# A change to a kernel

A Trainium2 kernel in raw Bass for eight cores. Each change is traced through the code before it is run; then its result is given, and at the end why.

## The reference

~~~python
import numpy as np
import jax
import jax.numpy as jnp
def _softmax(x, axis=-1):
    return jax.nn.softmax(x, axis=axis)
def _gelu(x):
    return jax.nn.gelu(x, approximate=True)
def _silu(x):
    return jax.nn.silu(x)
def _sigmoid(x):
    return jax.nn.sigmoid(x)
def _layernorm(x, axis=-1, eps=1e-5):
    m = jnp.mean(x, axis=axis, keepdims=True)
    v = jnp.var(x, axis=axis, keepdims=True)
    return (x - m) / jnp.sqrt(v + eps)
def _scatter_add(tgt, idx, src, axis=0):
    return tgt.at[idx].add(src)
def _segment_sum(src, seg, n):
    return jax.ops.segment_sum(src, seg, n)
kernel_name = 'mk_adaln_d1_jaxref_1024_7e81a6'
def setup_inputs(seed: int = 0):
    np.random.seed(seed)
    _w = jnp.asarray
    def _L0_attn_setup():
        import jax, jax.numpy as jnp
        import numpy as np
        K_HEADS = 16
        key = jax.random.key(seed)
        k1, k2 = jax.random.split(key)
        z = jax.random.normal(k1, (2, 2048, 1024), dtype=jnp.float32)
        W_qkv = jax.random.normal(k2, (3072, 1024), dtype=jnp.float32) * (1.0 / np.sqrt(1024))
        return {'z': z, 'W_qkv': W_qkv}
    _L0_attn_in = _L0_attn_setup()
    def _L0_ffn_setup():
        import jax, jax.numpy as jnp
        import numpy as np
        HIDDEN = 1024
        INNER = 4096
        def _weight_quant(w):
            scale = 1.0 / jnp.clip(jnp.mean(jnp.abs(w)), 1e-05)
            wq = jnp.clip(jnp.round(w * scale), -1.0, 1.0) / scale
            return w + jax.lax.stop_gradient(wq - w)
        def _act_quant(x):
            scale = 127.0 / jnp.clip(jnp.max(jnp.abs(x), axis=-1, keepdims=True), 1e-05)
            xq = jnp.clip(jnp.round(x * scale), -128.0, 127.0) / scale
            return x + jax.lax.stop_gradient(xq - x)
        def _bitlinear(x, w):
            return jnp.einsum('bsi,oi->bso', _act_quant(x), _weight_quant(w))
        key = jax.random.key(seed)
        k0, k1, k2, k3 = jax.random.split(key, 4)
        x = jax.random.normal(k0, (4, 2048, HIDDEN), dtype=jnp.float32)
        w_gate = jax.random.normal(k1, (INNER, HIDDEN), dtype=jnp.float32) / np.sqrt(HIDDEN)
        w_up = jax.random.normal(k2, (INNER, HIDDEN), dtype=jnp.float32) / np.sqrt(HIDDEN)
        w_down = jax.random.normal(k3, (HIDDEN, INNER), dtype=jnp.float32) / np.sqrt(INNER)
        return {'x': x, 'w_gate': w_gate, 'w_up': w_up, 'w_down': w_down}
    _L0_ffn_in = _L0_ffn_setup()
    _L0_c = _w((lambda *s: np.random.randn(*s).astype(np.float32) * 0.05)(8, 1024))
    _L0_wmod = _w((lambda *s: np.random.randn(*s).astype(np.float32) * 0.05)(1024, 6 * 1024) * (1024 ** -0.5))
    _d = {
        "L0_attn_z": _L0_attn_in["z"],
        "L0_attn_W_qkv": _L0_attn_in["W_qkv"],
        "L0_ffn_w_gate": _L0_ffn_in["w_gate"],
        "L0_ffn_w_up": _L0_ffn_in["w_up"],
        "L0_ffn_w_down": _L0_ffn_in["w_down"],
        "L0_c": _L0_c,
        "L0_wmod": _L0_wmod,
    }
    _x0 = _d["L0_attn_z"]
    _d["L0_attn_z"] = jax.random.normal(jax.random.fold_in(jax.random.key(seed), 1), (8, 2048, 1024), dtype=_x0.dtype)
    del _x0
    return _d
def reference(L0_attn_z, L0_attn_W_qkv, L0_ffn_w_gate, L0_ffn_w_up, L0_ffn_w_down, L0_c, L0_wmod):
    def _L0_attn_ref(z, W_qkv):
        import jax, jax.numpy as jnp
        import numpy as np
        K_HEADS = 16
        b, n, D = z.shape
        k = K_HEADS
        Dh = D // k
        qkv = jnp.einsum('bnd,ed->bne', z, W_qkv)
        qkv = qkv.reshape(b, n, k, 3, Dh).transpose(3, 0, 2, 1, 4)
        q, kk, v = (qkv[0], qkv[1], qkv[2])
        scale = 1.0 / jnp.sqrt(jnp.asarray(Dh, dtype=z.dtype))
        scores = jnp.einsum('bhnd,bhmd->bhnm', q, kk) * scale
        A = jax.nn.softmax(scores, axis=-1)
        out = jnp.einsum('bhnm,bhmd->bhnd', A, v)
        return out.transpose(0, 2, 1, 3).reshape(b, n, D)
    def _L0_ffn_ref(x, w_gate, w_up, w_down):
        import jax, jax.numpy as jnp
        import numpy as np
        HIDDEN = 1024
        INNER = 4096
        def _weight_quant(w):
            scale = 1.0 / jnp.clip(jnp.mean(jnp.abs(w)), 1e-05)
            wq = jnp.clip(jnp.round(w * scale), -1.0, 1.0) / scale
            return w + jax.lax.stop_gradient(wq - w)
        def _act_quant(x):
            scale = 127.0 / jnp.clip(jnp.max(jnp.abs(x), axis=-1, keepdims=True), 1e-05)
            xq = jnp.clip(jnp.round(x * scale), -128.0, 127.0) / scale
            return x + jax.lax.stop_gradient(xq - x)
        def _bitlinear(x, w):
            return jnp.einsum('bsi,oi->bso', _act_quant(x), _weight_quant(w))
        gate = jax.nn.silu(_bitlinear(x, w_gate))
        up = _bitlinear(x, w_up)
        return _bitlinear(gate * up, w_down)
    x = L0_attn_z
    mod = (_silu(L0_c) @ L0_wmod).reshape(L0_c.shape[0], 6, 1, -1)
    sa, ca, ga, sb, cb, gb = (mod[:, 0], mod[:, 1], mod[:, 2], mod[:, 3], mod[:, 4], mod[:, 5])
    ga = (2 * (ga >= 0) - 1) * jnp.maximum(jnp.abs(ga), 0.25)
    gb = (2 * (gb >= 0) - 1) * jnp.maximum(jnp.abs(gb), 0.25)
    h = _layernorm(x, axis=-1) * (1 + ca) + sa
    x = x + ga * _L0_attn_ref(h, L0_attn_W_qkv)
    h = _layernorm(x, axis=-1) * (1 + cb) + sb
    x = x + gb * _L0_ffn_ref(h, L0_ffn_w_gate, L0_ffn_w_up, L0_ffn_w_down)
    return x
~~~

## The kernel

This version passes the check below. Parts that the changes do not touch are left out, as marked.

~~~python
import numpy as np
import concourse.bass as bass
import concourse.mybir as mybir
from collections import deque
from concourse.bass_utils import run_bass_kernel_spmd
F32 = mybir.dt.float32
BF16 = mybir.dt.bfloat16
I32 = mybir.dt.int32
FP8 = mybir.dt.float8e4
AF = mybir.ActivationFunctionType
ALU = mybir.AluOpType
AX = mybir.AxisListType.X
D, T, NH, DH, NI = 1024, 2048, 16, 64, 4096
NP = NH // 2
NDB = D // 128
RND = 1.5 * 2.0 ** 23
EPS = 1e-5
ROOT = float(127 << 22)
TOP = 320.0
NPT = 8
class Lane:
    def __init__(self, nc, eng, name):
        self.e = eng
        self.sem = nc.alloc_semaphore("done_" + name)
        self.n = 0
        self.seen = {}
    def did(self, ins):
        ins.then_inc(self.sem, 1)
        self.n += 1
        return (self.sem, self.n)
    def need(self, *toks):
        for tok in toks:
            if tok is None:
                continue
            sem, val = tok
            if self.seen.get(id(sem), 0) < val:
                self.e.wait_ge(sem, val)
                self.seen[id(sem)] = val
class Flow:
    def __init__(self, nc, name):
        self.sem = nc.alloc_semaphore("dma_" + name)
        self.n = 0
    def go(self, lane, out, in_, **kw):
        lane.e.dma_start(out=out, in_=in_, **kw).then_inc(self.sem, 16)
        self.n += 16
        return (self.sem, self.n)
    def tok(self):
        return (self.sem, self.n) if self.n else None
def build_nc():
    nc = bass.Bass("TRN2", target_bir_lowering=False)
    PE, V = Lane(nc, nc.tensor, "pe"), Lane(nc, nc.vector, "dve")
    S, G = Lane(nc, nc.scalar, "act"), Lane(nc, nc.gpsimd, "pool")
    Y = Lane(nc, nc.sync, "sp")
    def din(name, shape, dt=F32):
        return nc.dram_tensor(name, shape, dt, kind="ExternalInput").ap()
# ... lines 56 to 67 left out
    bswap_d = din("bswap", [128, 128], BF16)
    cst_d = din("cst", [128, 4])
    x2_d = nc.dram_tensor("x2d", [4 * NP * 128, 512], F32, kind="Internal").ap()
    td_d = nc.dram_tensor("td", [128, 32768], FP8, kind="Internal").ap()
    out_d = nc.dram_tensor("outT", [D, T], F32, kind="ExternalOutput").ap()
    base = -(-nc.sbuf_base // 32) * 32
    KB = 1024
    def at(name, kb, shape, dt):
        return nc.alloc_sbuf_tensor_at(name, shape, dt, offset=base + int(kb * KB))[:]
    ident = at("ident", 0, [128, 128], F32)
    onesf = at("ones_f", 0.5, [128, 128], F32)
    onesb = at("ones_b", 1, [128, 128], BF16)
    bswap = at("b_swap", 1.25, [128, 128], BF16)
    cst = at("cst_s", 1.5, [128, 4], F32)
    modv = at("modv", 1.53125, [128, 48], F32)
    avec = at("avec", 1.71875, [128, 8], F32)
    bvec = at("bvec", 1.75, [128, 8], F32)
    gav = at("gav", 1.78125, [128, 8], F32)
    gbv = at("gbv", 1.8125, [128, 8], F32)
    gtmp = at("gtmp", 1.84375, [128, 16], F32)
    bns = at("bns", 1.90625, [128, 4 * 12], F32)
    bnm = at("bnm", 2.09375, [128, 8], F32)
    rstd = at("rstd", 2.125, [128, 8], F32)
    macc = at("macc", 206, [128, 96], F32)
    mstat = at("mstat", 2.34375, [128, 12], F32)
    nkm = at("nkm", 2.40625, [128, 16], F32)
    m1 = at("m1", 2.5625, [128, 16], F32)
    sc1 = at("sc1", 2.625, [128, 8], F32)
    sc2 = at("sc2", 2.65625, [128, 8], F32)
    o = 3
    tg = at("tg", o, [128, 32768], FP8)
    tu = at("tu", o + 32, [128, 32768], FP8)
    xin = [at("xin%d" % i, o + 4 * i, [128, 1024], F32) for i in range(8)]
    wm = [at("wm%d" % i, o + 32 + 4 * i, [128, 1024], F32) for i in range(6)]
    cB = at("cB", o + 56, [128, 1024], F32)
# ... lines 103 to 112 left out
    PT = [at("PT%d" % i, o + 2 * i, [128, 1024], BF16) for i in range(NPT)]
# ... lines 114 to 123 left out
    yrt = at("yrt", o + 12, [128, 512], F32)
    tdo = [at("tdo%d" % i, o + 14 + i, [128, 1024], FP8) for i in range(2)]
    Dc = at("Dc", o + 16, [128, 32], F32)
    o = 67
# ... lines 128 to 136 left out
    lam = at("lam", o + 27, [128, 256], F32)
    s2B = at("s2B", o + 28, [128, 256], F32)
    gmB = [at("gmB%d" % i, o + 29 + i, [128, 256], F32) for i in range(2)]
    gup = [at("gup%d" % i, 99 + 32 * i, [128, 32 * 256], F32) for i in range(2)]
    gq = [at("gq%d" % i, 99 + 32 * i, [128, 16 * 1024], BF16) for i in range(2)]
    o = 163
    sg = [at("sg%d" % i, o + 2 * i, [128, 512], F32) for i in range(2)]
    o = 189
    vq = [at("vq%d" % i, o + 2 * i, [128, 512], F32) for i in range(2)]
    mab = at("mab", o + 4, [128, 4 * 256], F32)
    dg2 = at("dg2", o + 8, [128, 512], F32)
    mab1 = at("mab1", o + 10, [128, 256], F32)
    o = 167
    dt8 = [at("dt8%d" % i, o + 4 * i, [128, 4096], FP8) for i in range(3)]
    xo = [at("xo%d" % i, o + 12 + 2 * i, [128, 512], F32) for i in range(3)]
    ot = [at("ot%d" % i, o + 18 + 2 * i, [128, 512], F32) for i in range(2)]
    psS = nc.alloc_psum_tensor("psS", [128, 2048], F32)[:]
    psV = nc.alloc_psum_tensor("psV", [128, 1024], F32)[:]
    psA, psD = psV[:, 0:512], psV[:, 512:1024]
    psP = nc.alloc_psum_tensor("psP", [128, 1024], F32)[:]
    def bankS(i):
        return psS[:, i * 512:(i + 1) * 512]
    def bankP(i):
        return psP[:, i * 512:(i + 1) * 512]
    blk = nc.Block()
    blk.__enter__()
    f_c = Flow(nc, "const")
    for dst, src in [(cst, cst_d), (ident, identf_d), (onesf, onesf_d), (onesb, onesb_d),
                     (bswap, bswap_d)]:
        f_c.go(Y, dst, src)
    t_const = f_c.go(Y, cB, bass.AP(c_d.tensor, 0, [[0, 128], [1, D]]))
    for lane in (V, S, PE, G):
        lane.need(t_const)
    t_silc = S.did(S.e.activation(cB, cB, AF.Silu))
    f_wm = [Flow(nc, "wm%d" % i) for i in range(6)]
    wm_free = [None] * 6
    wm_tok = {}
    modt = {}
    def mod_load(k):
        b = k % 6
        Y.need(wm_free[b])
        wm_tok[k] = f_wm[b].go(Y, wm[b], wmod_d[k * 128:(k + 1) * 128, :])
    mj = {"t": None}
    def mod_dot(k):
        b = k % 6
        V.need(wm_tok[k], t_silc, mj["t"])
        t = V.did(V.e.scalar_tensor_tensor(mjunk, wm[b], 1.0, cB, ALU.mult, ALU.mult,
                                           accum_out=modv[:, k:k + 1]))
        mj["t"] = wm_free[b] = modt[k] = t
    def gate_vec(dst, col):
        src = modv[:, col:col + 8]
        tq, uq = gtmp[:, 0:8], gtmp[:, 8:16]
        V.need(modt[col + 7], gate_vec_t[0])
        a = V.did(V.e.tensor_scalar(tq, src, 0.25, None, ALU.max))
        b = V.did(V.e.tensor_scalar(uq, src, -0.25, None, ALU.min))
        c_ = V.did(V.e.tensor_scalar(dst, src, 0.0, None, ALU.is_ge))
        V.need(b)
        d_ = V.did(V.e.tensor_sub(tq, tq, uq))
        V.need(d_)
        e_ = V.did(V.e.tensor_mul(dst, dst, tq))
        V.need(e_)
        gate_vec_t[0] = V.did(V.e.tensor_add(dst, dst, uq))
        return gate_vec_t[0]
# ... lines 200 to 203 left out
    def take_bank(b=None):
        if b is None:
            b = 1 if p_one[0] else p_next[0] % 2
            p_next[0] += 1
        PE.need(p_free[b])
        return b
    jobs = deque()
    job_state = {"cur": None, "due": 0.0}
    def job(n, needs, mm, after, cost):
        jobs.append((n, needs, mm, after))
        job_state["due"] += cost
    def run_jobs(budget):
        used = 0.0
        while used < budget:
            if job_state["cur"] is None:
                if not jobs:
                    return used
                n, needs, mm, after = jobs.popleft()
                needs()
                job_state["cur"] = [n, 0, mm, after, take_bank()]
            cur = job_state["cur"]
            ins, cost = cur[2](cur[1], bankP(cur[4]))
            cur[1] += 1
            used += cost
            job_state["due"] -= cost
            if cur[1] == cur[0]:
                tok = PE.did(ins)
                p_free[cur[4]] = cur[3](bankP(cur[4]), tok)
                job_state["cur"] = None
        return used
# ... lines 234 to 237 left out
    def load_wqk(c):
        G.need(wqk_free[c % 2])
        wqk_tok[c] = f_wqk[c % 2].go(G, wqk[c % 2], wqk_d[c * 128:(c + 1) * 128, :])
    def load_wv(p):
        G.need(wv_free[0])
        wv_tok[p] = f_wv.go(G, wv, wv_d[p * 128:(p + 1) * 128, :])
    exp_tok, s_tok, av_tok = {}, {}, {}
# ... lines 245 to 248 left out
    def half(hd):
        return slice(64 * hd, 64 * hd + 64)
    def job_qk(c, w, n):
        wt = wqk[c % 2]
        if w:
            dst = [Kz[c % 2][h][half(h), n * 512:(n + 1) * 512] for h in range(2)]
            reader = s_tok.get((c - 2) * 64 + 63)
        else:
            dst = [Qz[(4 * c + n) % 3][h][half(h), :] for h in range(2)]
            reader = s_tok.get((4 * c + n - 3) * 16 + 15)
        sb = sq_n[0] % 2
        sq_n[0] += 1
        st = {}
        def needs():
            PE.need(wqk_tok[c])
        def mm(i, bank):
            return PE.e.matmul(bank, wt[:, (w * 8 + i) * 128:(w * 8 + i + 1) * 128],
                               hA[:, i * T + n * 512:i * T + (n + 1) * 512],
                               start=(i == 0), stop=(i == 7)), 1.0
        def after(bank, tok):
            wqk_free[c % 2] = tok
            V.need(tok, reader)
            V.did(V.e.tensor_copy(dst[0], bank[half(0), :]))
            t = V.did(V.e.tensor_copy(dst[1], bank[half(1), :]))
            if w:
                k_tok[(c, n)] = t
            else:
                st["q"] = t
            S.need(t, sq_free[sb])
            st["sq"] = S.did(S.e.activation(sqn[sb], bank, AF.Square))
            return st["sq"]
        job(8, needs, mm, after, 8.0)
        def needs_n():
            PE.need(st["sq"])
        def mm_n(i, bank):
            return PE.e.matmul(bank, bswap, sqn[sb], start=True, stop=True), 1.0
        def after_n(bank, tok):
            sq_free[sb] = tok
            V.need(tok)
            if w:
                t = V.did(V.e.reduce_max(nkm[:, n:n + 1], bank, axis=AX))
                if n == 3:
                    V.need(t)
                    a = V.did(V.e.reduce_max(nkm[:, 4:5], nkm[:, 0:4], axis=AX))
                    V.need(a)
                    a = V.did(V.e.tensor_scalar(nkm[:, 5:6].bitcast(I32),
# ... lines 295 to 311 left out
    def job_v(p, u):
        def needs():
            PE.need(wv_tok[p])
        def mm(i, bank):
            k, db = i // 8, i % 8
            kt = 2 * u + k
            return PE.e.matmul(bank[:, k * 256:(k + 1) * 256],
                               hA[:, db * T + kt * 128:db * T + (kt + 1) * 128],
                               wv[:, db * 256:(db + 1) * 256],
                               start=(db == 0), stop=(db == 7)), 0.5
        def after(bank, tok):
            wv_free[0] = tok
            for j in range(2):
                c = 2 * p + j
                V.need(tok, av_tok.get((c - 3) * 64 + 63), ones_tok)
                dst = Vt[c % 3][:, u * 512:(u + 1) * 512].rearrange(
                    "p (k h e) -> p k h e", k=2, h=2)[:, :, :, 0:64]
                src = bank.rearrange("p (k j h e) -> p k j h e", k=2, j=2, h=2)[:, :, j, :, :]
                t = V.did(V.e.tensor_copy(dst, src))
                v_tok[(c, u)] = t
            return t
        job(16, needs, mm, after, 8.0)
# ... lines 334 to 338 left out
    for i in range(2):
        for h in range(2):
            ones_tok = G.did(G.e.memset(Kz[i][h], 0.0))
            G.need(ones_tok)
            row = 64 * (1 - h)
            ones_tok = G.did(G.e.memset(Kz[i][h][row:row + 1, :], 1.0))
            G.need(ones_tok)
    V.need(ones_tok)
    PE.need(ones_tok)
    load_wqk(0)
    load_wv(0)
    load_wqk(1)
    f_x = [Flow(nc, "x%d" % i) for i in range(8)]
    x_tok, x_free = {}, [None] * 8
    def x_load(t):
        Y.need(x_free[t % 8])
        x_tok[t] = f_x[t % 8].go(Y, xin[t % 8], x_d[t * 128:(t + 1) * 128, :])
    for k in range(6):
        mod_load(k)
    for t in range(4):
        x_load(t)
    for k in range(6, 16):
        mod_dot(k - 6)
        mod_load(k)
    for k in range(10, 16):
        mod_dot(k)
    V.need(modt[15])
    t_avec = V.did(V.e.tensor_scalar(avec, modv[:, 8:16], 1.0, None, ALU.add))
    for t in range(4, 8):
        x_load(t)
    bankS_free = [None] * 4
    bns_t = [None]
    for n in range(4):
        xt = []
        for i in range(4):
            t = n * 4 + i
            xs = xin[t % 8]
            V.need(x_tok[t], bns_t[0])
            V.e.bn_stats(bns[:, i * 12:i * 12 + 6], xs[:, 0:512])
            a = V.did(V.e.bn_stats(bns[:, i * 12 + 6:i * 12 + 12], xs[:, 512:1024]))
            V.need(a)
            xt.append(V.did(V.e.bn_aggr(bnm[:, 2 * i:2 * i + 2], bns[:, i * 12:i * 12 + 12])))
        bns_t[0] = xt[3]
        S.need(xt[3])
        var4 = bass.AP(bnm.tensor, 1, [[8, 128], [2, 4]])
        sd = S.did(S.e.activation(rstd[:, 0:4], var4, AF.Sqrt, bias=cst[:, 0:1]))
        V.need(sd)
        rs = V.did(V.e.reciprocal(rstd[:, 4:8], rstd[:, 0:4]))
        V.need(rs)
        for i in range(4):
            t = n * 4 + i
            xt[i] = V.did(V.e.tensor_scalar(xin[t % 8], xin[t % 8], bnm[:, 2 * i:2 * i + 1],
                                            rstd[:, 4 + i:5 + i], ALU.subtract, ALU.mult))
        PE.need(xt[3])
        last = [None, None]
        for db in range(8):
            b = db % 4
            PE.need(bankS_free[b])
            for i in range(4):
                t = n * 4 + i
                ins = PE.e.transpose(bankS(b)[:, i * 128:(i + 1) * 128],
                                     xin[t % 8][:, db * 128:(db + 1) * 128], ident)
            tp = PE.did(ins)
            dst = hA[:, db * T + n * 512:db * T + (n + 1) * 512]
            if db % 2:
                S.need(tp, t_avec)
                bankS_free[b] = last[0] = S.did(S.e.activation(
                    dst, bankS(b), AF.Identity, scale=avec[:, db:db + 1], bias=modv[:, db:db + 1]))
            else:
                V.need(tp, t_avec)
                bankS_free[b] = last[1] = V.did(V.e.tensor_scalar(
                    dst, bankS(b), avec[:, db:db + 1], modv[:, db:db + 1], ALU.mult, ALU.add))
        for i in range(4):
            x_free[(n * 4 + i) % 8] = tp
        if n < 2:
            for i in range(4):
                x_load(8 + n * 4 + i)
        if n == 0:
            for k in range(16, 22):
                mod_load(k)
        PE.need(last[0], last[1])
        norm_k = job_qk(0, 1, n)
        job_v(0, 2 * n)
        norm_k()
        job_v(0, 2 * n + 1)
        run_jobs(1e9)
    job_qk(0, 0, 0)()
    run_jobs(1e9)
    f_st = [Flow(nc, "stg%d" % i) for i in range(4)]
    st_free = [None] * 4
    st_n = [0]
    tern_tok = {}
    mean_tok = [None, None, None]
    p1_last = [None]
    f_td = [Flow(nc, "tdo%d" % i) for i in range(2)]
    bg = deque()
    def piece_mean(m, k):
        src = (wg_d, wu_d, wd_d)[m]
        st = {}
        def load():
            b = st["b"] = st_n[0] % 4
            st_n[0] += 1
            Y.need(st_free[b])
            st["t"] = f_st[b].go(Y, stg[b], src[:, k * 1024:(k + 1) * 1024])
        def red():
            b = st["b"]
            V.need(st["t"])
            st_free[b] = mean_tok[m] = V.did(V.e.reduce_sum(
                macc[:, m * 32 + k:m * 32 + k + 1], stg[b], axis=AX, apply_absolute_value=True))
        return load, [red]
    def piece_tern(m, k):
        src = (wg_d, wu_d, wd_d)[m]
        st = {}
        def load():
            b = st["b"] = st_n[0] % 4
            st_n[0] += 1
            Y.need(st_free[b])
            st["t"] = f_st[b].go(Y, stg[b], src[:, k * 1024:(k + 1) * 1024])
        def p1():
            b = st["b"]
            G.need(st["t"], scale_tok[m])
            t = G.did(G.e.tensor_scalar(stg[b], stg[b], mstat[:, 4 * m + 1:4 * m + 2], RND,
                                        ALU.mult, ALU.add))
            G.need(t)
            st["p1"] = G.did(G.e.tensor_scalar(stg[b], stg[b], RND + 1.0, RND - 1.0,
                                               ALU.min, ALU.max))
# ... lines 465 to 481 left out
    def job_scale(m):
        ms = mstat[:, 4 * m:4 * m + 4]
        def needs():
            V.need(mean_tok[m])
            t = V.did(V.e.reduce_sum(ms[:, 2:3], macc[:, m * 32:(m + 1) * 32], axis=AX))
            PE.need(t)
        def mm(i, bank):
            return PE.e.matmul(bank[:, 0:1], onesf, ms[:, 2:3], start=True, stop=True), 0.5
        def after(bank, tok):
            V.need(tok)
            t = V.did(V.e.tensor_scalar(ms[:, 0:1], bank[:, 0:1], 1.0 / (NI * D), 1e-5,
                                        ALU.mult, ALU.max))
            V.need(t)
            scale_tok[m] = V.did(V.e.reciprocal(ms[:, 1:2], ms[:, 0:1]))
            return t
        jobs.appendleft((1, needs, mm, after))
        job_state["due"] += 0.5
    def piece_mod(k):
        return (lambda: mod_load(k)), [lambda: mod_dot(k)]
    def vec_b():
        V.need(modt[39])
        vb_tok[0] = V.did(V.e.tensor_scalar(bvec, modv[:, 32:40], 1.0, None, ALU.add))
# ... lines 504 to 521 left out
    def bg_tick(step, start=None):
        for _ in range(len(later)):
            when, part = later.popleft()
            if when <= step:
                part()
            else:
                later.append((when, part))
        if start and bg:
            load, parts = bg.popleft()
            load()
            for i, part in enumerate(parts):
                later.append((step + start + 3 * i, part))
    f_xr = [Flow(nc, "xr%d" % i) for i in range(2)]
    f_x2 = [Flow(nc, "x2s%d" % i) for i in range(2)]
# ... lines 536 to 540 left out
    def load_xr(g):
        c, q = g // 4, g % 4
        b = g % 2
        Y.need(f_x2[b].tok())
        xr_tok[g] = f_xr[b].go(Y, xr[b], xT_d[c * 128:(c + 1) * 128, q * 512:(q + 1) * 512])
    def emit_scores(s):
        g, kt = s // 16, s % 16
        c, q = g // 4, g % 4
        b = s % 2
        PE.need(s_free[b], k_tok[(c, kt // 4)], q_tok[(c, q)])
        for hd in range(2):
            ins = PE.e.matmul(bankS(2 * b + hd), Kz[c % 2][hd][:, kt * 128:(kt + 1) * 128],
                              Qz[g % 3][hd], start=True, stop=True)
        s_tok[s] = PE.did(ins)
    def emit_exp(s):
        b = s % 2
        S.need(s_tok[s], av_tok.get(s - NPT))
        exp_tok[s] = s_free[b] = S.did(S.e.activation(
            PT[s % NPT], psS[:, b * 1024:(b + 1) * 1024], AF.Exp, scale=0.125))
# ... lines 560 to 570 left out
        av_tok[s] = PE.did(ins)
# ... lines 572 to 596 left out
    al_tok = {}
    ln = {"x2n_free": None, "lb": [None, None], "lq": [None, None], "lam": None, "dg1": None}
    al_free = [None, None]
    def bc3(ap2, rep):
        return ap2.unsqueeze(1).broadcast_to([128, rep, ap2.shape[1]])
    def norm2_stages(g):
        q, off = g // 2, (g % 2) * 256
        st = {}
        x3 = x2n.rearrange("p (c t) -> p c t", c=8)
        def load():
            for c in range(NP):
                Y.need(x2_tok[(c, q)])
            Y.need(ln["x2n_free"], wqk_free[0], wqk_free[1])
            src = bass.AP(x2_d.tensor, q * NP * 128 * 512 + off,
                          [[512, 128], [128 * 512, NP], [1, 256]])
            st["x"] = f_x2n.go(Y, x3, src)
        def cast(j):
            def f():
                b = j % 2
                S.need(st["x"], ln["lb"][b], ln["lq"][b])
                S.e.activation(lb[b], x2n[:, j * 512:(j + 1) * 512], AF.Copy)
                st["c%d" % j] = S.did(S.e.activation(lq[b], x2n[:, j * 512:(j + 1) * 512],
                                                     AF.Square))
            return f
        def stat(j):
            def f():
                b = j % 2
                if j == 0:
                    st["b"] = take_bank(0)
                bank = bankP(st["b"])
                PE.need(st["c%d" % j])
                for k in range(2):
                    PE.e.matmul(bank[:, 0:256], onesb, lb[b][:, k * 256:(k + 1) * 256],
                                start=(j == 0 and k == 0), stop=False)
                for k in range(2):
                    ins = PE.e.matmul(bank[:, 256:512], onesb, lq[b][:, k * 256:(k + 1) * 256],
                                      start=False, stop=(j == 3 and k == 1))
                ln["lb"][b] = ln["lq"][b] = st["mm"] = PE.did(ins)
            return f
        def var():
            bank = bankP(st["b"])
            V.need(st["mm"])
            t = V.did(V.e.tensor_scalar(lmu, bank[:, 0:256], 1.0 / D, None, ALU.mult))
            V.need(t)
            t = V.did(V.e.tensor_mul(lrs, lmu, lmu))
            V.need(t)
            t = V.did(V.e.scalar_tensor_tensor(lvr, bank[:, 256:512], 1.0 / D, lrs,
                                               ALU.mult, ALU.subtract))
            p_free[st["b"]] = t
            S.need(t)
            st["sd"] = S.did(S.e.activation(lvr, lvr, AF.Sqrt, bias=cst[:, 0:1]))
        def apply1():
            V.need(st["sd"])
            t = V.did(V.e.reciprocal(lrs, lvr))
            V.need(t)
            a = V.did(V.e.tensor_mul(lmu, lmu, lrs))
            t = V.did(V.e.tensor_tensor(x3, x3, bc3(lrs, 8), ALU.mult))
            V.need(a, t)
            st["n"] = V.did(V.e.tensor_tensor(x3, x3, bc3(lmu, 8), ALU.subtract))
        def affine():
            S.need(st["n"], vb_tok[0])
            for c in range(8):
                sl = x2n[:, c * 256:(c + 1) * 256]
                t = S.did(S.e.activation(sl, sl, AF.Identity, scale=bvec[:, c:c + 1],
                                         bias=modv[:, 24 + c:25 + c]))
            st["h"] = t
        def absmax():
            V.need(st["h"], ln["lam"])
            st["am"] = V.did(V.e.tensor_reduce(lam, x2n.rearrange("p (c t) -> p t c", c=8),
                                               AX, ALU.max, apply_absolute_value=True))
        def maxT():
            b = st["b2"] = take_bank(0)
            PE.need(st["am"])
            for k in range(2):
                ins = PE.e.transpose(bankP(b)[:, k * 128:(k + 1) * 128],
                                     lam[:, k * 128:(k + 1) * 128], ident)
            ln["lam"] = tp = PE.did(ins)
            mm1 = m1[:, 2 * g:2 * g + 2]
            V.need(tp)
            t = V.did(V.e.reduce_max(mm1, bankP(b)[:, 0:256].rearrange("p (k t) -> p k t", k=2),
                                     axis=AX))
            p_free[b] = t
            V.need(t)
            t = V.did(V.e.tensor_scalar(mm1, mm1, EPS, None, ALU.max))
            V.need(t)
            t = V.did(V.e.reciprocal(sc1[:, 0:2], mm1))
            V.need(t)
            t = V.did(V.e.tensor_scalar(sc1[:, 0:2], sc1[:, 0:2], 127.0, None, ALU.mult))
            V.need(scale_tok[0])
            t = V.did(V.e.tensor_scalar(sc1[:, 2:4], mm1, mstat[:, 0:1], 1.0 / 127.0,
                                        ALU.mult, ALU.mult))
            V.need(t, ln["dg1"])
            for k in range(4):
                t = V.did(V.e.tensor_scalar(dg1[:, k * 128:(k + 1) * 128], ident,
                                            sc1[:, k:k + 1], None, ALU.mult))
            st["dg"] = t
# ... lines 693 to 737 left out
    LAST = 32 * 16
    av_due = deque(range(LAST))
    def due(s):
        return (s // 16) * 16 + 5.5 + 0.76 * (s % 16)
    side = deque()
    step = 0
    while av_due:
        s = step
        if s < LAST:
# ... lines 747 to 756 left out
            emit_exp(s)
        while av_due and due(av_due[0]) <= s and av_due[0] <= s - 2:
            emit_av(av_due.popleft())
        if s < LAST:
            run_jobs(job_state["due"] / max(1, 15 - kt))
        if s >= 31 * 16:
            if not side and (0 not in hq_tok) and not gv["done"]:
                gv["done"] = True
                p_one[0] = True
                side.extend(norm2_stages(0))
            if side:
                side.popleft()()
        bg_tick(s, 7 if (s % 16) in (0, 3, 5, 8, 11, 13) else None)
        step += 1
    while side:
        side.popleft()()
    for _ in range(30):
        bg_tick(step)
        step += 1
    run_jobs(1e9)
    gv_tok["b"] = gate_vec(gbv, 40)
    f_dt = [Flow(nc, "dt%d" % i) for i in range(3)]
    f_xo = [Flow(nc, "xo%d" % i) for i in range(3)]
    f_out = [Flow(nc, "out%d" % i) for i in range(3)]
    dt_tok, xo_tok = {}, {}
    dt_free = [None] * 3
    g_free, u_free = [None, None], [None, None]
    sg_free = [None, None]
    gup_tok = {}
    mab_tok = {}
    gq_tok = {}
    gq_free = [None, None]
    gm_tok, gm_free = {}, [None, None]
    ff = {"s2": None, "s2free": None, "vq": [None, None], "mab_free": None, "dg2": None,
          "mab1": None}
    att_end = [av_tok[LAST - 1], exp_tok[LAST - 1], st_free]
    def run_side(n):
        for _ in range(n):
            if side:
                side.popleft()()
    def emit_A(g, hook):
        gb = gup[g % 2]
        PE.need(hq_tok[g])
        if g == 0:
            PE.need(exp_tok[LAST - 1], exp_tok[LAST - 2])
        def second(i):
            b = i % 2
            V.need(st_a[i][1], st_a[i][0])
            if i == 0 and g == 0:
                V.need(av_tok[LAST - 1])
            if i == 0:
                V.need(gq_free[g % 2])
            t = V.did(V.e.tensor_tensor(gb[:, i * 512:(i + 1) * 512], sg[b], bankS(2 + b),
                                        ALU.mult))
            sg_free[b] = u_free[b] = t
            gup_tok[(g, i)] = t
            if i % 4 == 3:
                V.need(t, ff["mab_free"], f_x2[0].tok(), f_x2[1].tok())
                v = gb[:, (i - 3) * 512:(i + 1) * 512].rearrange("p (o t) -> p t o", o=8)
                mab_tok[g] = V.did(V.e.tensor_reduce(
                    mab[:, (i // 4) * 256:(i // 4 + 1) * 256], v, AX, ALU.max,
                    apply_absolute_value=True))
        st_a = {}
        for i in range(16):
            b = i % 2
            if g == 0:
                PE.need(tern_tok[(0, 2 * i + 1)], tern_tok[(1, 2 * i + 1)])
            PE.need(g_free[b])
            for o_ in range(2):
                for db in range(8):
                    w = ((2 * i + o_) * 8 + db) * 128
                    ins = PE.e.matmul(bankS(b)[:, o_ * 256:(o_ + 1) * 256], tg[:, w:w + 128],
                                      hq[g % 2][:, db * 256:(db + 1) * 256],
                                      start=(db == 0), stop=(db == 7))
            tG = PE.did(ins)
            PE.need(u_free[b])
            for o_ in range(2):
                for db in range(8):
                    w = ((2 * i + o_) * 8 + db) * 128
                    ins = PE.e.matmul(bankS(2 + b)[:, o_ * 256:(o_ + 1) * 256], tu[:, w:w + 128],
                                      hq[g % 2][:, db * 256:(db + 1) * 256],
                                      start=(db == 0), stop=(db == 7))
            tU = PE.did(ins)
            hq_free[g % 2] = tU
            V.need(tG, al_tok[g], sg_free[b])
            ty = V.did(V.e.tensor_tensor(
                sg[b].rearrange("p (o t) -> p o t", o=2),
                bankS(b).rearrange("p (o t) -> p o t", o=2), bc3(alB[g % 2], 2), ALU.mult))
            g_free[b] = al_free[g % 2] = ty
            S.need(ty)
            st_a[i] = (S.did(S.e.activation(sg[b], sg[b], AF.Silu)), tU)
            if i:
                second(i - 1)
            hook(i)
        second(15)
    def quant_stages(g):
        gb, gqb = gup[g % 2], gq[g % 2]
        st = {}
        def comb():
            V.need(mab_tok[g], ff["mab1"])
            st["m"] = ff["mab_free"] = V.did(V.e.reduce_max(
                mab1, mab.rearrange("p (j t) -> p t j", j=4), axis=AX))
        def maxT():
            b = take_bank(1)
            PE.need(st["m"])
            for k in range(2):
                ins = PE.e.transpose(bankP(b)[:, k * 128:(k + 1) * 128],
                                     mab1[:, k * 128:(k + 1) * 128], ident)
            ff["mab1"] = tp = PE.did(ins)
            V.need(tp)
            m2, s2, gm = sc2[:, 0:2], sc2[:, 2:4], sc2[:, 4:6]
            t = V.did(V.e.reduce_max(m2, bankP(b)[:, 0:256].rearrange("p (k t) -> p k t", k=2),
                                     axis=AX))
            p_free[b] = t
            V.need(t)
            t = V.did(V.e.tensor_scalar(m2, m2, EPS, None, ALU.max))
            V.need(t)
            t = V.did(V.e.reciprocal(s2, m2))
            V.need(t)
            t = V.did(V.e.tensor_scalar(s2, s2, 127.0, None, ALU.mult))
            a = V.did(V.e.tensor_mul(gm, m2, m1[:, 2 * g:2 * g + 2]))
            V.need(a, scale_tok[1], scale_tok[2])
            a = V.did(V.e.tensor_scalar(gm, gm, mstat[:, 4:5], mstat[:, 8:9], ALU.mult, ALU.mult))
            V.need(a)
            a = V.did(V.e.tensor_scalar(gm, gm, 1.0 / (127.0 * 127.0), None, ALU.mult))
            V.need(a, ff["dg2"])
            for k in range(4):
                t = V.did(V.e.tensor_scalar(dg2[:, k * 128:(k + 1) * 128], ident,
                                            sc2[:, 2 + k:3 + k], None, ALU.mult))
            st["dg"] = t
        def spread():
            b = take_bank(1)
            PE.need(st["dg"])
            for k in range(4):
                ins = PE.e.matmul(bankP(b)[:, k * 128:(k + 1) * 128], onesf,
                                  dg2[:, k * 128:(k + 1) * 128], start=True, stop=True)
            ff["dg2"] = t = PE.did(ins)
            V.need(t, gm_free[g % 2])
            st["s2"] = V.did(V.e.tensor_copy(s2B, bankP(b)[:, 0:256]))
            p_free[b] = gm_tok[g] = V.did(V.e.tensor_copy(gmB[g % 2], bankP(b)[:, 256:512]))
        def quant(i):
            def f():
                b = i % 2
                V.need(st["s2"], ff["vq"][b], f_x2[0].tok(), f_x2[1].tok())
                t = V.did(V.e.tensor_tensor(
                    vq[b].rearrange("p (o t) -> p o t", o=2),
                    gb[:, i * 512:(i + 1) * 512].rearrange("p (o t) -> p o t", o=2),
                    bc3(s2B, 2), ALU.mult))
                S.need(t)
                t = S.did(S.e.activation(vq[b], vq[b], AF.Identity, bias=cst[:, 1:2]))
                G.need(t)
                ff["vq"][b] = gq_tok[(g, i)] = G.did(G.e.tensor_scalar(
                    gqb[:, i * 1024:i * 1024 + 512], vq[b], RND, None, ALU.subtract))
            return f
        return [comb, maxT, spread] + [quant(i) for i in range(16)]
    c_n = [0]
    cp = {"fin": [None, None], "ot": [None, None]}
    def c_loads(g, dp):
        n = c_n[0]
        c_n[0] += 1
        q, off = g // 2, (g % 2) * 256
        for k in range(2):
            d = 2 * dp + k
            b = (2 * n + k) % 3
            Y.need(dt_free[b])
            if n == 0:
                Y.need(f_td[0].tok(), f_td[1].tok(), *st_free)
            dt_tok[(g, d)] = (f_dt[b].go(Y, dt8[b], td_d[:, d * 4096:(d + 1) * 4096]), b)
        b = n % 3
        Y.need(f_out[b].tok())
        src = bass.AP(x2_d.tensor, (q * NP + 2 * dp) * 128 * 512 + off,
                      [[512, 128], [128 * 512, 2], [1, 256]])
        xo_tok[(g, dp)] = (f_xo[b].go(Y, xo[b].rearrange("p (k t) -> p k t", k=2), src), b)
    def emit_C(g, hook, nxt):
        gqb = gq[g % 2]
        for dp in range(4):
            b = dp % 2
            bank = (psA, psD)[b]
            PE.need((av_free, den_free)[b][0])
            for k in range(2):
                d = 2 * dp + k
                tok, wb = dt_tok[(g, d)]
                PE.need(tok)
                for oc in range(32):
                    if k == 0 and oc % 2 == 0:
                        PE.need(gq_tok[(g, oc // 2)])
                    ins = PE.e.matmul(bank[:, k * 256:(k + 1) * 256],
                                      dt8[wb][:, oc * 128:(oc + 1) * 128],
# ... lines 945 to 968 left out
    def hook_A(i):
        run_side(2)
        if bg or later:
            bg_tick(step + 6 * hook_n[0], 5 if bg else None)
            run_jobs(1e9)
            hook_n[0] += 1
    hook_n = [0]
    def drain_side():
        while side:
            side.popleft()()
    def mixed(a, b):
        a, b = deque(a), deque(b)
        while a or b:
            if a:
                side.append(a.popleft())
            if b:
                side.append(b.popleft())
    def next_loads(g):
        def nxt(dp):
            if dp < 3:
                c_loads(g, dp + 1)
            elif g < 7:
                c_loads(g + 1, 0)
        return nxt
# ... lines 993 to 1013 left out
def kernel(L0_attn_z, L0_attn_W_qkv, L0_ffn_w_gate, L0_ffn_w_up, L0_ffn_w_down,
# ... lines 1015 to 1018 left out
    B = z.shape[0]
    ac = np.ascontiguousarray
    W = np.asarray(L0_attn_W_qkv, f32).reshape(NP, 2, 3, DH, NDB, 128)
    W = W.transpose(2, 0, 5, 4, 1, 3).reshape(3, NP, 128, NDB, 128)
    wqk = ac(np.stack([W[0], W[1]], axis=2).reshape(NP * 128, 2048))
    wv = ac(W[2].reshape(4, 2, 128, NDB, 128).transpose(0, 2, 3, 1, 4).reshape(4 * 128, 2048))
    def ffn_in(w):
        return ac(np.asarray(w, f32).reshape(32, 128, NDB, 128).transpose(3, 0, 2, 1)
                  .reshape(128, 32768))
# ... lines 1028 to 1032 left out
    shared = {
# ... lines 1034 to 1037 left out
        "cst": np.tile(np.array([[EPS, RND, -RND, 0.0]], f32), (128, 1)),
# ... lines 1039 to 1053 left out
~~~

## The check

Each version is built for the chip and then run in the instruction-level simulator with its race detector on. The run must end, and the outputs must be finite and agree with the reference within bounds. A version can fail by a data race, a semaphore race, a deadlock, NaN or inf, wrong values, a read of memory that it has not written, or a refusal by the build. The simulator fills memory that was never written with NaN and refuses most reads of bytes that still belong to an earlier tile.

## Change 1, to the kernel above

~~~diff
--- before.py
+++ after.py
@@ -87,7 +87,7 @@
     gtmp = at("gtmp", 1.84375, [128, 16], F32)
     bns = at("bns", 1.90625, [128, 4 * 12], F32)
     bnm = at("bnm", 2.09375, [128, 8], F32)
-    rstd = at("rstd", 2.125, [128, 8], F32)
+    rstd = at("rstd", 2.125, [128, 12], F32)
     macc = at("macc", 206, [128, 96], F32)
     mstat = at("mstat", 2.34375, [128, 12], F32)
     nkm = at("nkm", 2.40625, [128, 16], F32)
@@ -140,16 +140,16 @@
     gup = [at("gup%d" % i, 99 + 32 * i, [128, 32 * 256], F32) for i in range(2)]
     gq = [at("gq%d" % i, 99 + 32 * i, [128, 16 * 1024], BF16) for i in range(2)]
     o = 163
-    sg = [at("sg%d" % i, o + 2 * i, [128, 512], F32) for i in range(2)]
+    sg = [at("sg%d" % i, (o, o + 2, o + 35)[i], [128, 512], F32) for i in range(3)]
     o = 189
     vq = [at("vq%d" % i, o + 2 * i, [128, 512], F32) for i in range(2)]
-    mab = at("mab", o + 4, [128, 4 * 256], F32)
-    dg2 = at("dg2", o + 8, [128, 512], F32)
-    mab1 = at("mab1", o + 10, [128, 256], F32)
+    mab = at("mab", o + 4, [128, 512], F32)
+    mab1 = at("mab1", o + 6, [128, 256], F32)
+    dg2 = at("dg2", o + 7, [128, 512], F32)
+    ot = [at("ot%d" % i, o + 11 + 2 * i, [128, 512], F32) for i in range(2)]
     o = 167
-    dt8 = [at("dt8%d" % i, o + 4 * i, [128, 4096], FP8) for i in range(3)]
-    xo = [at("xo%d" % i, o + 12 + 2 * i, [128, 512], F32) for i in range(3)]
-    ot = [at("ot%d" % i, o + 18 + 2 * i, [128, 512], F32) for i in range(2)]
+    dt8 = [at("dt8%d" % i, o + 4 * i, [128, 4096], FP8) for i in range(4)]
+    xo = [at("xo%d" % i, o + 16 + 2 * i, [128, 512], F32) for i in range(3)]
     psS = nc.alloc_psum_tensor("psS", [128, 2048], F32)[:]
     psV = nc.alloc_psum_tensor("psV", [128, 1024], F32)[:]
     psA, psD = psV[:, 0:512], psV[:, 512:1024]
@@ -267,7 +267,7 @@
                                start=(i == 0), stop=(i == 7)), 1.0
         def after(bank, tok):
             wqk_free[c % 2] = tok
-            V.need(tok, reader)
+            V.need(tok, reader, ones_tok)
             V.did(V.e.tensor_copy(dst[0], bank[half(0), :]))
             t = V.did(V.e.tensor_copy(dst[1], bank[half(1), :]))
             if w:
@@ -343,8 +343,6 @@
             row = 64 * (1 - h)
             ones_tok = G.did(G.e.memset(Kz[i][h][row:row + 1, :], 1.0))
             G.need(ones_tok)
-    V.need(ones_tok)
-    PE.need(ones_tok)
     load_wqk(0)
     load_wv(0)
     load_wqk(1)
@@ -357,39 +355,34 @@
         mod_load(k)
     for t in range(4):
         x_load(t)
-    for k in range(6, 16):
-        mod_dot(k - 6)
-        mod_load(k)
-    for k in range(10, 16):
-        mod_dot(k)
-    V.need(modt[15])
-    t_avec = V.did(V.e.tensor_scalar(avec, modv[:, 8:16], 1.0, None, ALU.add))
-    for t in range(4, 8):
-        x_load(t)
     bankS_free = [None] * 4
     bns_t = [None]
-    for n in range(4):
-        xt = []
+    stat_t, norm_t = {}, {}
+    def stats(n):
         for i in range(4):
-            t = n * 4 + i
-            xs = xin[t % 8]
-            V.need(x_tok[t], bns_t[0])
+            xs = xin[(n * 4 + i) % 8]
+            V.need(x_tok[n * 4 + i], bns_t[0])
             V.e.bn_stats(bns[:, i * 12:i * 12 + 6], xs[:, 0:512])
             a = V.did(V.e.bn_stats(bns[:, i * 12 + 6:i * 12 + 12], xs[:, 512:1024]))
             V.need(a)
-            xt.append(V.did(V.e.bn_aggr(bnm[:, 2 * i:2 * i + 2], bns[:, i * 12:i * 12 + 12])))
-        bns_t[0] = xt[3]
-        S.need(xt[3])
+            a = V.did(V.e.bn_aggr(bnm[:, 2 * i:2 * i + 2], bns[:, i * 12:i * 12 + 12]))
+        S.need(a)
         var4 = bass.AP(bnm.tensor, 1, [[8, 128], [2, 4]])
+        mu4 = bass.AP(bnm.tensor, 0, [[8, 128], [2, 4]])
         sd = S.did(S.e.activation(rstd[:, 0:4], var4, AF.Sqrt, bias=cst[:, 0:1]))
-        V.need(sd)
+        V.need(sd, norm_t.get(n - 1))
         rs = V.did(V.e.reciprocal(rstd[:, 4:8], rstd[:, 0:4]))
         V.need(rs)
+        bns_t[0] = stat_t[n] = V.did(V.e.scalar_tensor_tensor(
+            rstd[:, 8:12], mu4, -1.0, rstd[:, 4:8], ALU.mult, ALU.mult))
+    def normalize(n):
+        S.need(stat_t[n])
         for i in range(4):
-            t = n * 4 + i
-            xt[i] = V.did(V.e.tensor_scalar(xin[t % 8], xin[t % 8], bnm[:, 2 * i:2 * i + 1],
-                                            rstd[:, 4 + i:5 + i], ALU.subtract, ALU.mult))
-        PE.need(xt[3])
+            xs = xin[(n * 4 + i) % 8]
+            norm_t[n] = S.did(S.e.activation(xs, xs, AF.Identity, scale=rstd[:, 4 + i:5 + i],
+                                             bias=rstd[:, 8 + i:9 + i]))
+    def turn(n):
+        PE.need(norm_t[n])
         last = [None, None]
         for db in range(8):
             b = db % 4
@@ -400,7 +393,7 @@
                                      xin[t % 8][:, db * 128:(db + 1) * 128], ident)
             tp = PE.did(ins)
             dst = hA[:, db * T + n * 512:db * T + (n + 1) * 512]
-            if db % 2:
+            if db % 2 or db == 4:
                 S.need(tp, t_avec)
                 bankS_free[b] = last[0] = S.did(S.e.activation(
                     dst, bankS(b), AF.Identity, scale=avec[:, db:db + 1], bias=modv[:, db:db + 1]))
@@ -413,17 +406,41 @@
         if n < 2:
             for i in range(4):
                 x_load(8 + n * 4 + i)
-        if n == 0:
+        if n == 1:
             for k in range(16, 22):
                 mod_load(k)
         PE.need(last[0], last[1])
+    def project(n):
         norm_k = job_qk(0, 1, n)
         job_v(0, 2 * n)
         norm_k()
+        norm_q = job_qk(0, 0, 0) if n == 3 else None
         job_v(0, 2 * n + 1)
+        if norm_q:
+            norm_q()
         run_jobs(1e9)
-    job_qk(0, 0, 0)()
-    run_jobs(1e9)
+    for k in range(6, 12):
+        mod_dot(k - 6)
+        mod_load(k)
+    for t in range(4, 8):
+        x_load(t)
+    stats(0)
+    normalize(0)
+    for k in range(12, 16):
+        mod_dot(k - 6)
+        mod_load(k)
+    for k in range(10, 16):
+        mod_dot(k)
+    V.need(modt[15])
+    t_avec = V.did(V.e.tensor_scalar(avec, modv[:, 8:16], 1.0, None, ALU.add))
+    turn(0)
+    for n in range(4):
+        if n < 3:
+            stats(n + 1)
+            normalize(n + 1)
+        project(n)
+        if n < 3:
+            turn(n + 1)
     f_st = [Flow(nc, "stg%d" % i) for i in range(4)]
     st_free = [None] * 4
     st_n = [0]
@@ -775,13 +792,13 @@
         step += 1
     run_jobs(1e9)
     gv_tok["b"] = gate_vec(gbv, 40)
-    f_dt = [Flow(nc, "dt%d" % i) for i in range(3)]
+    f_dt = [Flow(nc, "dt%d" % i) for i in range(4)]
     f_xo = [Flow(nc, "xo%d" % i) for i in range(3)]
     f_out = [Flow(nc, "out%d" % i) for i in range(3)]
     dt_tok, xo_tok = {}, {}
-    dt_free = [None] * 3
+    dt_free = [None] * 4
     g_free, u_free = [None, None], [None, None]
-    sg_free = [None, None]
+    sg_free = [None, None, None]
     gup_tok = {}
     mab_tok = {}
     gq_tok = {}
@@ -799,23 +816,28 @@
         PE.need(hq_tok[g])
         if g == 0:
             PE.need(exp_tok[LAST - 1], exp_tok[LAST - 2])
+            V.need(f_x2[0].tok(), f_x2[1].tok())
         def second(i):
             b = i % 2
             V.need(st_a[i][1], st_a[i][0])
-            if i == 0 and g == 0:
-                V.need(av_tok[LAST - 1])
             if i == 0:
                 V.need(gq_free[g % 2])
-            t = V.did(V.e.tensor_tensor(gb[:, i * 512:(i + 1) * 512], sg[b], bankS(2 + b),
-                                        ALU.mult))
-            sg_free[b] = u_free[b] = t
+            gs = gb[:, i * 512:(i + 1) * 512]
+            t = V.did(V.e.tensor_tensor(gs, sg[i % 3], bankS(2 + b), ALU.mult))
+            u_free[b] = t
             gup_tok[(g, i)] = t
-            if i % 4 == 3:
-                V.need(t, ff["mab_free"], f_x2[0].tok(), f_x2[1].tok())
-                v = gb[:, (i - 3) * 512:(i + 1) * 512].rearrange("p (o t) -> p t o", o=8)
-                mab_tok[g] = V.did(V.e.tensor_reduce(
-                    mab[:, (i // 4) * 256:(i // 4 + 1) * 256], v, AX, ALU.max,
-                    apply_absolute_value=True))
+            S.need(t)
+            st_b[i] = S.did(S.e.activation(sg[i % 3], gs, AF.Abs))
+        def third(i):
+            V.need(st_b[i])
+            if i == 0:
+                V.need(ff["mab_free"])
+                t = V.did(V.e.tensor_copy(mab, sg[i % 3]))
+            else:
+                V.need(mab_tok[g])
+                t = V.did(V.e.tensor_max(mab, mab, sg[i % 3]))
+            sg_free[i % 3] = mab_tok[g] = t
+        st_b = {}
         st_a = {}
         for i in range(16):
             b = i % 2
@@ -838,24 +860,27 @@
                                       start=(db == 0), stop=(db == 7))
             tU = PE.did(ins)
             hq_free[g % 2] = tU
-            V.need(tG, al_tok[g], sg_free[b])
+            V.need(tG, al_tok[g], sg_free[i % 3])
             ty = V.did(V.e.tensor_tensor(
-                sg[b].rearrange("p (o t) -> p o t", o=2),
+                sg[i % 3].rearrange("p (o t) -> p o t", o=2),
                 bankS(b).rearrange("p (o t) -> p o t", o=2), bc3(alB[g % 2], 2), ALU.mult))
             g_free[b] = al_free[g % 2] = ty
             S.need(ty)
-            st_a[i] = (S.did(S.e.activation(sg[b], sg[b], AF.Silu)), tU)
+            st_a[i] = (S.did(S.e.activation(sg[i % 3], sg[i % 3], AF.Silu)), tU)
             if i:
                 second(i - 1)
+            if i > 1:
+                third(i - 2)
             hook(i)
         second(15)
+        third(14)
+        third(15)
     def quant_stages(g):
         gb, gqb = gup[g % 2], gq[g % 2]
         st = {}
         def comb():
             V.need(mab_tok[g], ff["mab1"])
-            st["m"] = ff["mab_free"] = V.did(V.e.reduce_max(
-                mab1, mab.rearrange("p (j t) -> p t j", j=4), axis=AX))
+            st["m"] = ff["mab_free"] = V.did(V.e.tensor_max(mab1, mab[:, 0:256], mab[:, 256:512]))
         def maxT():
             b = take_bank(1)
             PE.need(st["m"])
@@ -897,16 +922,16 @@
         def quant(i):
             def f():
                 b = i % 2
-                V.need(st["s2"], ff["vq"][b], f_x2[0].tok(), f_x2[1].tok())
+                V.need(st["s2"], ff["vq"][b])
                 t = V.did(V.e.tensor_tensor(
                     vq[b].rearrange("p (o t) -> p o t", o=2),
                     gb[:, i * 512:(i + 1) * 512].rearrange("p (o t) -> p o t", o=2),
                     bc3(s2B, 2), ALU.mult))
                 S.need(t)
                 t = S.did(S.e.activation(vq[b], vq[b], AF.Identity, bias=cst[:, 1:2]))
-                G.need(t)
-                ff["vq"][b] = gq_tok[(g, i)] = G.did(G.e.tensor_scalar(
-                    gqb[:, i * 1024:i * 1024 + 512], vq[b], RND, None, ALU.subtract))
+                S.need(t)
+                ff["vq"][b] = gq_tok[(g, i)] = S.did(S.e.activation(
+                    gqb[:, i * 1024:i * 1024 + 512], vq[b], AF.Identity, bias=cst[:, 2:3]))
             return f
         return [comb, maxT, spread] + [quant(i) for i in range(16)]
     c_n = [0]
@@ -917,7 +942,7 @@
         q, off = g // 2, (g % 2) * 256
         for k in range(2):
             d = 2 * dp + k
-            b = (2 * n + k) % 3
+            b = (2 * n + k) % 4
             Y.need(dt_free[b])
             if n == 0:
                 Y.need(f_td[0].tok(), f_td[1].tok(), *st_free)
~~~

### Trace

1. The hunks, in order.
- `rstd` grows to [128,12].
- SBUF layout: third `sg`; `mab` smaller in place; `mab1`, `dg2`, `ot` moved; fourth `dt8`; `xo` moved.
- `job_qk.after` adds `ones_tok` to its V wait; the global `V.need(ones_tok)` and `PE.need(ones_tok)` go.
- The prologue splits into `stats`, `normalize` (now on ScalarE), `turn`, `project`.
- db 4 is evacuated by ScalarE; `mod_load(16..21)` moves to n==1; new call order.
- `f_dt`, `dt_free` get 4 entries, `sg_free` 3.
- `emit_A`: `f_x2` wait hoisted, `av_tok` wait dropped, Abs into `sg`, running max `third`.
- `comb` becomes `tensor_max`; `quant` ends on ScalarE with `cst[:, 2:3]`; `dt8` slot `% 4`.

2. `rstd`: 2.125 KiB is byte 2176, plus 48 gives 2224; `mstat` starts at byte 2400. It fits.

3. Layout in KiB: sg0 163-165, sg1 165-167, dt8 167-183, xo 183-189, vq 189-193, mab 193-195, mab1 195-196, dg2 196-198, sg2 198-200, ot 200-204, macc 206. These are disjoint from each other. Before, the highest of them was `mab1`, ending at 200, so 200-204 is new ground for this phase, and 198-200 changes owner. What else lies at 163-206 (lines 103-136) is left out, as are the writers of `ot` in `emit_C`. First writes of sg2 and `mab` are by V, behind the hoisted `V.need(f_x2[0].tok(), f_x2[1].tok())`.

4. `ones_tok`. Does PE read `Kz` before the memsets end? `emit_scores` waits on `k_tok`, a V copy issued after `V.need(tok, reader, ones_tok)`, so the order carries through. The name is a variable of `build_nc`, set before `project(0)` calls `after`; `job_v.after` has its own wait on it. `Vt` or `Qz` memsets in lines 334-338 are left out; their readers also follow V copies that waited on the last pool token.

5. `stats`. `bnm` is rewritten in `stats(n+1)` after `V.need(..., bns_t[0])`, the token of the scalar_tensor_tensor, last reader of `bnm` (`mu4`), which itself follows `V.need(sd)` for the Sqrt read of `var4`. `rstd[:, 0:4]` is rewritten by Sqrt(n+1) after `S.need(a)`; V had waited on `rs` of n before that. `rstd[:, 4:12]` is rewritten after `V.need(sd, norm_t.get(n - 1))`, and `normalize(n-1)` is traced earlier, so the token exists. The literal partition step 8 is taken up in step 6.

6. `mu4` and `var4` are `[[8,128],[2,4]]` on `bnm.tensor`; `bnm` stays [128,8], so dim 0 steps one row, as the Trainium skill's "SBUF — State Buffer" requires. Offset 0 picks columns 0,2,4,6, the means. bias = -mu·rstd, scale = rstd, so `x*rstd - mu*rstd` is the layernorm. Both inputs start at partition 0.

7. x slots. `x_load(4..7)` precede `stats(1)`. `turn(0)` sets `x_free[0..3] = tp` and loads 8-11, before `stats(2)` is traced (order: turn0, stats1, norm1, project0, turn1, stats2). `turn(1)` loads 12-15 before `stats(3)`. `tp` follows `PE.need(norm_t[n])`, which follows the V stats reads through `stat_t`. `norm_t[n]` is the last of four ScalarE activations, each incrementing `done_act`, so the count covers all four.

8. wm slots. k=6..11: `mod_dot(0..5)`, each freeing its slot before `mod_load`. k=12..15: dots 6..9, then dots 10..15. `mod_load(16..21)` uses slots 4,5,0,1,2,3 with `wm_free` from dots 10,11,12,13,14,15. All traced before `turn(1)`. The SP queue waits only on V dots and PE transposes that need no later load: no cycle.

9. `turn` banks. db 4 uses bank 0, evacuated by S after `tp`, itself after `PE.need(bankS_free[0])` from V at db 0. `last[0]` is db 7 and `last[1]` is db 6, covering S (1,3,4,5,7) and V (0,2,6). `t_avec` follows `modt[15]` and exists before `turn(0)`.

10. `project(3)`: job order K-proj, V, norm_k, Q-proj, V, norm_q, alternating banks of `psP` through `take_bank`. `sb` alternates, so K and Q use different `sqn`. Q's `after_n` may need `nkm` results of n==3; norm_k is queued earlier on the same queue; the end of `after_n` is left out. Q(0,0) reads `hA` columns 0-511, covered by `turn(0)`.

11. `emit_A`, `sg` ring. Iteration i order on V: `ty(i)` into sg[i%3], `second(i-1)`, `third(i-2)`. i=3 writes sg0 and waits on `sg_free[0]`, set by `third(0)` in iteration 2. i=15 writes sg0, freed by `third(12)` in iteration 14. Next group: sg0 from `third(15)`, sg1 from `third(13)`, sg2 from `third(14)`. Abs overwrites sg[i%3] after `S.need(t)`, the multiply that read it. `third` waits on `st_b[i]` and the previous `mab_tok[g]`. No cycle: Abs(i-1) needs only `second(i-1)`, already ahead of `third(i-1)` on V.

12. Does `quant` overwrite `gb` while Abs still reads it? `gq` aliases `gup`; `quant(i)` follows `s2`, `spread`, `maxT`, `comb`, and `comb` waits on `mab_tok[g]` = `third(15)`, after Abs(15). Closed, provided `comb` is called after `emit_A(g)`; the driver lines are left out. `third(0)` of g+1 waits on `ff["mab_free"]`; that holds comb(g) only if comb ran as a hook by iteration 1, since `third(0)` runs in iteration 2 before `hook(2)`. Earlier the first `mab` write came at `second(3)` in iteration 4. With `run_side(2)` and `mixed`, `comb` heads its list and pops at `hook(0)` if `side` starts with it; a later call would also read a wrong `mab`. The deciding lines 993-1013 are left out.

13. Dropped `V.need(av_tok[LAST - 1])`. It guarded the first `gup[0]` write. Is it implied? `load_xr`/`f_x2` stores carry the attention output; the last stores depend on the last AV matmuls, and all were issued before `emit_A(0)` as the old use of `f_x2[..].tok()` suggests, though `finish_group` is left out. Independently, `second(0)` waits on `tU`, a PE token counted after `av_tok[LAST-1]` on `done_pe`; the Trainium skill's "PSUM — Partial Sum Buffer" states matmuls complete in program order. That closes it.

14. Values of `mab`: max over i of |gs|, columns (o,t); `comb` folds o=0,1 to 256 tokens. Same quantity as before. Abs is among the fillers of every table set per the Trainium skill's "ScalarE: Activation LUTs".

15. `quant`: `cst[:, 2]` is -RND. vq+RND is stored in fp32, then `S.need(t)` orders the second activation; subtracting is exact and integers up to 127 are exact in bf16. The write `gqb[:, i*1024:+512]` covers bytes i·2048 to +1024 of `gb` chunk i, read by the V multiply it transitively follows. `ff["vq"][b]` is the S token. The dropped `f_x2` wait is covered by the hoisted one on V, if `quant` is traced after `emit_A(0)`, which `mab_tok` forces.

16. `dt8` slots: n=0 uses 0,1; n=1 uses 2,3; n=2 uses 0,1 after `dt_free`. `wb` travels with the token; the line setting `dt_free` is left out. dt8[3] takes 179-183, formerly `xo`, and its first load (n=1) follows the n==0 waits on SP; `xo` moves onto 183-189, formerly `xo`/`ot` ground.

17. No printed line gives a fault. The riskiest new accesses are the earlier `mab` write in `third(0)`, closed by `V.need(ff["mab_free"])`, and sg2/`ot` on bytes whose earlier owners are unprinted, of which sg2 is behind the hoisted `f_x2` wait. A data race there is the remaining possibility; the forecast is a pass.

Verdict before the run: it passes the check (chance of passing: 66 in 100).

### Result

The version passed the check.

## Why change 1 passed

A near version produced NaN or inf:

~~~text
NonfiniteError: dt.float32@psS_set:[[2048, 128], [1, 1024]]_acted has 64 nonfinite elements, 0.048828125%
~~~

From that version to this one:

~~~diff
--- before.py
+++ after.py
@@ -413,11 +413,11 @@
     def project(n):
         norm_k = job_qk(0, 1, n)
-        if n == 0:
-            norm_q[0] = job_qk(0, 0, 0)
         job_v(0, 2 * n)
         norm_k()
+        norm_q = job_qk(0, 0, 0) if n == 3 else None
         job_v(0, 2 * n + 1)
+        if norm_q:
+            norm_q()
         run_jobs(1e9)
-    norm_q = [None]
     for k in range(6, 12):
         mod_dot(k - 6)
@@ -442,6 +442,4 @@
         if n < 3:
             turn(n + 1)
-    norm_q[0]()
-    run_jobs(1e9)
     f_st = [Flow(nc, "stg%d" % i) for i in range(4)]
     st_free = [None] * 4
~~~

The near version points at `sqn`, a two-slot buffer. Each `job_qk` call takes `sb = sq_n[0] % 2`, its Square writes `sqn[sb]`, and `mm_n` reads it later. Its free token, `sq_free[sb]`, is set in `after_n`. The rule comes from the code: a norm job must run before the second later `job_qk` call reuses its slot.

Here `project(3)` has `norm_q = job_qk(0, 0, 0) if n == 3 else None` and calls `norm_q()` before its `run_jobs(1e9)`. K(3) and Q take opposite slots, Q's Square waits on the `sq_free` of K(2)'s norm, and no `job_qk` call comes between Q's Square and its norm. In the original kernel, `job_qk(0, 0, 0)()` gave the same protection.

The near version called K(0), Q, K(1), K(2), K(3) and deferred `norm_q[0]()` to the end. K(2) shares Q's slot, so its squares replaced Q's before Q's norm read them. Every access was ordered, so there was no race to report.

The message's pattern `[[2048, 128], [1, 1024]]` on `psS` matches the Exp in `emit_exp`, and 64 of 128·1024 = 131072 is 0.0488%. The wrong norms likely reach the scores through the row of ones in `Kz`. That step lies in the left-out end of `after_n`, so the link to the non-finite values is likely, not shown. The chip is not run.

The trace in hindsight. The forecast was right. Step 10 came closest: "K and Q use different `sqn`" is true. It did not ask whether a later Square overwrites a slot before its norm job reads it, and step 17 ranked `mab`, sg2 and `ot` as riskier.

One slip is in step 3, "the highest of them was `mab1`". Its list includes `macc`, already at 206; the conclusion about 200-204 stands. Another is in step 17, which calls the early `mab` write closed by `V.need(ff["mab_free"])`, although step 12 had left that to unprinted lines.

Steps 3, 4, 10, 12 and 16 rested on left-out lines, as did the first half of step 13. The pass settles, for the simulator only, the `ff["mab_free"]` timing, the earlier owners of 198-204 and the `dt_free` handling.

To carry over. When a producer job is moved away from its deferred consumer, list in call order every user of the rotating scratch slot between them. A free token that only the consumer sets does not stop an overwrite that comes before the consumer runs.
